# A change to a kernel

A Trainium2 kernel in raw Bass. Each change is traced through the code before it is run; then its result is given, and at the end why.

## The inputs

The reference program's inputs, by name, type and shape:

~~~text
x: float32 [16, 256, 256]
ctx_1024: float32 [16, 77, 256]
L0_xattn_sa_norm_w: float32 [256]
L0_xattn_sa_wq: float32 [256, 256]
L0_xattn_sa_wk: float32 [256, 256]
L0_xattn_sa_wv: float32 [256, 256]
L0_xattn_sa_wo: float32 [256, 256]
L0_xattn_ca_norm_w: float32 [256]
L0_xattn_ca_wq: float32 [256, 256]
L0_xattn_ca_wk: float32 [256, 256]
L0_xattn_ca_wv: float32 [256, 256]
L0_xattn_ca_wo: float32 [256, 256]
L0_xattn_mlp_norm_w: float32 [256]
L0_xattn_w_gate: float32 [256, 1024]
L0_xattn_w_up: float32 [256, 1024]
L0_xattn_w_down: float32 [1024, 256]
L1_xattn_norm1_w: float32 [256]
L1_xattn_norm1_b: float32 [256]
L1_xattn_norm2_w: float32 [256]
L1_xattn_norm2_b: float32 [256]
L1_xattn_norm3_w: float32 [256]
L1_xattn_norm3_b: float32 [256]
L1_xattn_gamma1: float32 [256]
L1_xattn_gamma2: float32 [256]
L1_xattn_fc1_w: float32 [4, 256]
L1_xattn_fc1_b: float32 [4]
L1_xattn_fc2_w: float32 [256, 4]
L1_xattn_fc2_b: float32 [256]
~~~

## The kernel

This version passes the check below. Parts that the changes do not touch are left out, as marked.

~~~python
from contextlib import ExitStack
import concourse.bass as bass
from concourse import mybir
F32 = mybir.dt.float32
F32R = mybir.dt.float32r
ALU = mybir.AluOpType
ACT = mybir.ActivationFunctionType
AX_X = mybir.AxisListType.X
P = 128
B, T, D = 16, 256, 256
SKV = 77
SKV2 = SKV + 1
NH, HD = 16, 16
INNER = 1024
FC = 4
C = D // P
QT = T // P
M = INNER // P
PAIRS = 4
RMS_EPS = 1e-6
LN_EPS = 1e-5
HEAD_SCALE = HD ** -0.5
L1_SCALE = D ** -0.5
PARTS = ((0, 0), (0, 1), (1, 0))
ATTN_W = ["sa_wq", "sa_wk", "sa_wv", "sa_wo", "ca_wq", "ca_wk", "ca_wv", "ca_wo"]
# ... lines 26 to 32 stand in the diff
    """,
    "act": """
        hi.6@-2 cT.ca@0 aT.sa@0 o.ca.1@-1 hi.7@-2 ws.0@5 v.ca@0 s2e@-3 aT.ca@-1 ws.1@5 nXT@-2 p2T@-3 norm.mlp@-1 h1@0 norm.ca@0 T.mlp@-1 v.sa@1 T.ca@0
        norm.sa@2 ws.10@1 gu.0@-1 gu.1@-1 maxT.sa@1 hi.0@-1 qk.ca@0 hi.1@-1 gu.2@-1 E.sa.0@1 E.sa.1@1 gu.3@-1 ws.2@5 nFT@-2 ws.5@3 hi.2@-1 E.sa.2@1 E.sa.3@1
        ws.3@4 hi.3@-1 E.sa.4@1 sce@-2 gu.4@-1 E.sa.5@1 o.sa.0@1 gu.5@-1 E.sa.6@1 pT@-2 hi.4@-1 E.sa.7@1 h4@-2 ws.4@4 hi.5@-1 ws.7@2 T.sa@2 ws.8@2 maxT.ca@0
        f2@-2 gu.6@-1 o.sa.1@1 qk.sa@2 E.ca.0@0 gu.7@-1 ws.6@3 E.ca.1@0 nCT@-2 E.ca.2@0 ws.9@2 E.ca.3@0 o.ca.0@0
    """,
    "dve": """
        oT.sa@0 gu.7@-2 cT.ca@0 aT.sa@0 s2@-3 wo.sa@0 oT.ca@-1 S.sa.0@1 p2T@-3 ws.1@4 aT.ca@-1 dn@-2 S.sa.1@1 wo.ca@-1 S.sa.2@1 S.sa.3@1 ms.mlp@-1 S.sa.4@1
        xn.mlp@-1 ws.2@4 ms.ca@0 S.sa.5@1 pv2@-3 ws.3@4 ws.4@4 ws.0@5 T.mlp@-1 xn.ca@0 S.sa.6@1 S.sa.7@1 maxsplit.sa@1 T.ca@0 lnstat.nf@-2 gu.0@-1 out@-3
        ws.9@1 gu.1@-1 qk.ca@0 lncen.nf@-2 gu.2@-1 gu.3@-1 ws.10@1 sc@-2 ms.sa@2 scn@-2 ws.5@4 gu.4@-1 S.ca.0@0 S.ca.1@0 ws.6@2 gu.5@-1 ws.7@2 xn.sa@2
        S.ca.2@0 S.ca.3@0 maxsplit.ca@0 lnstat.nx@-1 T.sa@2 lnstat.nc@-2 ws.8@2 lncen.nx@-1 gu.6@-1 qk.sa@2 lncen.nc@-2
    """,
    "pe": """
        pv.ca.0@-1 s2@-3 cT.ca@0 aT.sa@0 pv.ca.1@-1 v.ca@0 wo.sa@0 oT.ca@-1 dnp.5@-2 S.sa.0@1 nXT@-2 aT.ca@-1 dnp.6@-2 dnp.7@-2 S.sa.1@1 wo.ca@-1 S.sa.2@1
        p2T@-3 S.sa.3@1 S.sa.4@1 pv2@-3 S.sa.5@1 T.mlp@-1 v.sa@1 S.sa.6@1 S.sa.7@1 gu.0@-1 T.ca@0 gu.1@-1 maxT.sa@1 qk.ca@0 gu.2@-1 dnp.0@-1 E.sa.0@1 E.sa.1@1
        gu.3@-1 nFT@-2 dnp.1@-1 E.sa.2@1 E.sa.3@1 pv.sa.0@1 sc@-2 E.sa.4@1 gu.4@-1 E.sa.5@1 S.ca.0@0 pv.sa.1@1 gu.5@-1 S.ca.1@0 E.sa.6@1 pv.sa.2@1 pT@-2
        E.sa.7@1 S.ca.2@0 h4@-2 dnp.2@-1 S.ca.3@0 T.sa@2 pv.sa.3@1 f2@-2 maxT.ca@0 gu.6@-1 qk.sa@2 dnp.3@-1 E.ca.0@0 gu.7@-1 E.ca.1@0 oT.sa@1 nCT@-2 dnp.4@-1
        E.ca.2@0 E.ca.3@0
# ... lines 52 to 67 left out
RINGS = {
    "ring": (2, users("pe", lambda s: s[0] in ("qk", "v", "wo", "cT", "maxT", "S", "E", "oT", "aT") or s[0] == "T" and s[1] != "mlp")),
    "mring": (2, users("pe", lambda s: s[0] in MRING_STEPS or s == ("T", "mlp"))),
    "od": (1, users("pe", lambda s: s[0] == "pv" and s[2] % (QT if s[1] == "sa" else 1) == 0)),
    "probs": (2, users("act", lambda s: s[0] == "E" and s[2] % 2 == 0)),
    "xn": (1, users("act", lambda s: s[0] == "norm" and s[1] != "mlp")),
    "hT": (1, users("act", lambda s: s[0] == "T" and s[1] != "mlp")),
    "qkT": (1, users("act", lambda s: s[0] == "qk")),
    "mT": (1, users("act", lambda s: s[0] == "maxT")),
# ... lines 77 to 82 left out
        self.sem, self.per = sem, per
    def at(self, n, j):
        return n * self.per + j
def not_first(n, back=1):
    return not isinstance(n, int) or n >= back
def at_first(n):
    return isinstance(n, int) and n == 0
def build(nc, x, ctx, w, vecs, norm_w, fc1t, fc1b, fc2t, fc2b, out):
    st = ExitStack()
    with st:
        def sb(name, shape, dt=F32):
            return st.enter_context(nc.sbuf_tensor(name, shape, dt))
        def sem(name):
            return st.enter_context(nc.semaphore(name))
        def sig(name, per):
            return Signal(sem(name), per)
        wt = {n: [sb(f"{n}_{p}", [P, C, D], F32R) for p in ("hi", "lo")] for n in ATTN_W}
        for n in ("gate", "up"):
            wt[n] = [sb(f"{n}_{p}", [P, C, INNER], F32R) for p in ("hi", "lo")]
        wt["down"] = [sb(f"down_{p}", [P, M, D], F32R) for p in ("hi", "lo")]
        W_ORDER = ATTN_W + ["gate", "up", "down"]
        normw = sb("normw", [P, 9, C])
        NORM_AT = {"sa": 0, "ca": 1, "mlp": 2}
        bc = sb("bc", [P, len(ROWS), D])
        FOLDED = {"sa_wq": "sa", "sa_wk": "sa", "sa_wv": "sa", "ca_wq": "ca", "gate": "mlp", "up": "mlp"}
        fc1t_sb = sb("fc1t_sb", [P, C, FC])
        fc1b_sb = sb("fc1b_sb", [FC, 1])
        fc2_sb = sb("fc2_sb", [FC + 1, D])
        ident = sb("ident", [P, P])
        half_neg = sb("half_neg", [P, QT])
        x_sb = sb("x_sb", [P, QT, D])
        x_res = sb("x_res", [P, QT, D])
        ctx_sb = sb("ctx_sb", [SKV, D])
        h1 = sb("h1", [P, QT, D])
        h1_ca = sb("h1_ca", [P, QT, D])
        h2 = sb("h2", [P, QT, D])
# ... lines 119 to 121 left out
        xn_a = sb("xn_a", [P, QT, D])
        xn_m = sb("xn_m", [P, QT, D])
        hT_a = [sb(f"hT_a_{p}", [P, C, T], F32R) for p in ("hi", "lo")]
        hT_m = [sb(f"hT_m_{p}", [P, C, T], F32R) for p in ("hi", "lo")]
        cT = [sb(f"cT_{p}", [P, C, SKV2], F32R) for p in ("hi", "lo")]
        qkT = sb("qkT", [P, C, 4, T], F32R)
        KW = {"sa": T, "ca": SKV2}
        qT = qkT[:, :, 0:2, :]
        kT = {t: qkT[:, :, 2:4, 0:KW[t]] for t in KW}
        SLOTS = 2 * PAIRS
# ... lines 132 to 145 stand in the diff
        atT = [sb(f"atT_{p}", [P, C, T], F32R) for p in ("hi", "lo")]
        hid = sb("hid", [P, 2, T])
        HID = 3
        hidT = [sb(f"hidT_{p}", [P, HID, T], F32R) for p in ("hi", "lo")]
        ctx_l = sb("ctx_l", [SKV, 1, D])
        buf = [sb(f"l1_buf{i}", [P, QT, D]) for i in range(5)]
        h3 = sb("h3", [P, QT, D])
        cross = buf[0]
        nF, nC, sp2 = buf[1], buf[2], buf[3]
        t1 = buf[3]
        nFT = nCT = p2T = buf[4]
        o_sb = sb("o_sb", [P, QT, D])
# ... lines 158 to 179 left out
        ring = [st.enter_context(nc.psum_tensor(f"ring{i}", [P, 2, 512], F32)) for i in range(2)]
        down_ps = st.enter_context(nc.psum_tensor("down_ps", [P, QT, D], F32))
        od = st.enter_context(nc.psum_tensor("od", [P, 2, T], F32))
        mring = [st.enter_context(nc.psum_tensor(f"mring{i}", [P, 512], F32)) for i in range(2)]
        W_GROUPS = {"sa_in": ("sa_wq", "sa_wk"), "sa_out": ("sa_wv", "sa_wo"), "ca": ("ca_wq", "ca_wk", "ca_wv", "ca_wo"),
# ... lines 185 to 189 left out
        s_wlo = sem("weights_lo")
        s_cset = sem("const_set")
        s_vset = sem("const_vector_set")
        s_bcmm = sem("rows_broadcast_mm")
        s_bc = sem("rows_broadcast")
        s_fold = sem("rows_folded")
        x_in = sig("x_in", 16)
        xr_in = sig("x_res_in", 16)
        c_in = sig("ctx_in", 16)
# ... lines 199 to 212 stand in the diff
            S[k] = sig(k, per)
        for k, per in (("gu", M), ("tanh", M), ("ga", M), ("hid", M), ("hidhi", M), ("hidlo", M), ("dnp", M), ("h1", 1), ("h3", 1),
                       ("nFTmm", 1), ("nFT", C), ("nXTmm", 1), ("nXT", C), ("scmm", 1), ("lmx", 1), ("lnm", 1),
                       ("lp", QT), ("xf", 1), ("lrec", 1), ("lpn", QT), ("pTmm", 1), ("lpT", 1), ("h4", 1), ("g5", 1),
                       ("f2", 1), ("cross", 1), ("nCTmm", 1), ("nCT", C), ("s2", 1), ("smx", 1), ("snm", 1),
                       ("sp2", QT), ("srec", 1), ("p2Tmm", 1), ("p2T", 1), ("pv2", 1), ("t1", QT), ("base", 4), ("o", 1)):
            S[k] = sig(k, per)
        for t, (_, q) in LN.items():
            for k, per in (("stat", 2 * q + 1), ("rs", 1), ("cen", q)):
# ... lines 222 to 227 left out
        def freed(ring, step):
# ... lines 229 to 233 left out
                         "sc": (S["xf"], 1), "pT": (S["lpT"], 1), "h4": (S["g5"], 1), "f2": (S["cross"], 1),
                         "nCT": (S["nCT"], C), "s2": (S["sp2"], QT), "p2T": (S["p2T"], 1), "pv2": (S["t1"], QT)}[name]]
            return {
                "ring": lambda: [{"T": lambda: (S[tag, "lo"], 1), "qk": lambda: (S[tag, "qklo"], 2), "v": lambda: (S[tag, "vz"], 1),
                                  "S": lambda: (S[tag, "mx"], (k + 1) * (1 if tag == "sa" else 2)),
                                  "E": lambda: (S[tag, "exp"], k + 1), "wo": lambda: (S[tag, "res"], 1),
                                  "cT": lambda: (S["cTlo"], 1), "maxT": lambda: (S[tag, "mT"], 1),
                                  "oT": lambda: (S[tag, "at"], 1), "aT": lambda: (S[tag, "atlo"], 1)}[name]()],
                "od": lambda: [(S[tag, "o"], k // (QT if tag == "sa" else 1) + 1)],
# ... lines 243 to 250 stand in the diff
            }[ring]()
        def tile_of(ring, step):
            tiles, used = RINGS[ring]
            return [u for u, _ in used].index(step) % tiles
        def before(ring, step, n):
            tiles, used = RINGS[ring]
            k = [u for u, _ in used].index(step)
            same = [i for i in range(len(used)) if (i - k) % tiles == 0]
            for i, wrap in [(i, 0) for i in reversed(same) if i < k] + [(i, 1) for i in reversed(same)]:
# ... lines 260 to 268 left out
        ring_tile = lambda step: ring[tile_of("ring", step)]
        mring_tile = lambda step: mring[tile_of("mring", step)]
        SPLIT = {t: (hT_m if t == "mlp" else hT_a) for t in NORM_AT}
        XN = {"sa": xn_a, "ca": xn_a, "mlp": xn_m}
        NORM_SRC = {"sa": x_sb, "ca": h1_ca, "mlp": h2}
        def wait_norm_source(eng, tag, n):
            if tag == "sa":
                eng.wait_ge(x_in.sem, x_in.at(n, 16))
            elif tag == "ca":
                eng.wait_ge(S["h1"].sem, S["h1"].at(n, 1))
            else:
                eng.wait_ge(S["ca", "res"].sem, S["ca", "res"].at(n, 1))
        def norm_tile(tag):
            return mring_tile(("T", "mlp"))[:] if tag == "mlp" else ring_tile(("T", tag))[:, 0, :]
# ... lines 283 to 285 left out
            tiles = QT if tag == "sa" else 1
            return k // (2 * tiles), (k // 2) % tiles, 2 * (k % 2), k // 2
        def granule(g, tag):
            return probs[:, tile_of("probs", ("E", tag, 2 * g))]
        def run(eng, engine, todo):
            def one(it):
                for (name, *args), ahead in STEPS[engine]:
                    n = it + ahead
                    if not isinstance(n, int) or 0 <= n < B:
                        todo[name](n, *args)
            for it in range(-MAX_AHEAD, FIRST):
                one(it)
            with eng.Fori(FIRST, LAST) as it:
                one(it)
            for it in range(LAST, B - MIN_AHEAD):
                one(it)
        block = st.enter_context(nc.Block())
        @block.sync
        def _(sp):
            x_v = x.rearrange("b (q p) d -> b p q d", p=P)
            o_v = out.rearrange("b (q p) d -> b p q d", p=P)
            sp.dma_start(x_sb[:], x_v[0]).then_inc(x_in.sem, 16)
            sp.dma_start(normw[:].rearrange("p n c -> p (n c)"), norm_w).then_inc(s_small, 16)
            for k in range(0, len(ROWS), QT):
                sp.dma_start(buf[k // QT][0:1, :, :], vecs[k:k + QT, :].rearrange("(o n) d -> o n d", o=1)).then_inc(s_small, 16)
            sp.dma_start(fc1t_sb[:], fc1t.rearrange("(c p) h -> p c h", p=P)).then_inc(s_small, 16)
            sp.dma_start(fc1b_sb[:], fc1b.rearrange("(h o) -> h o", o=1)).then_inc(s_small, 16)
            sp.dma_start(fc2_sb[0:FC, :], fc2t).then_inc(s_small, 16)
            sp.dma_start(fc2_sb[FC:FC + 1, :], fc2b.rearrange("(o d) -> o d", o=1)).then_inc(s_small, 16)
            sp.dma_start(ctx_sb[:], ctx[0]).then_inc(c_in.sem, 16)
            def load_w(n, k):
                if at_first(n):
                    name = W_ORDER[k]
                    if STAGE_AFTER[k]:
                        sp.wait_ge(s_wlo, C * STAGE_AFTER[k])
                    sp.dma_start(stage_of(k).rearrange("p (c n) -> p c n", n=w[name].shape[1]),
                                 w[name].rearrange("(c p) n -> p c n", p=P)).then_inc(s_w[name][0], 16)
            def load_x(n):
                if not isinstance(n, int) or n > 0:
                    sp.wait_ge(S["sa", "xn"].sem, S["sa", "xn"].at(n - 1, QT))
                    sp.dma_start(x_sb[:], x_v[n]).then_inc(x_in.sem, 16)
            def load_res(n):
                if not_first(n):
                    sp.wait_ge(S["sa", "res"].sem, S["sa", "res"].at(n - 1, 1))
                sp.dma_start(x_res[:], x_v[n]).then_inc(xr_in.sem, 16)
            def load_ctx(n):
                if not isinstance(n, int) or n > 0:
                    sp.wait_ge(S["cTmm"].sem, S["cTmm"].at(n - 1, 1))
                    sp.dma_start(ctx_sb[:], ctx[n]).then_inc(c_in.sem, 16)
            def load_ctx_l(n):
                if not_first(n):
                    sp.wait_ge(S["nXTmm"].sem, S["nXTmm"].at(n - 1, 1))
                sp.dma_start(ctx_l[:, 0, :], ctx[n]).then_inc(cl_in.sem, 16)
# ... lines 339 to 372 stand in the diff
            nc.gpsimd.memset(ident[:], 0.0).then_inc(s_cset, 1)
# ... lines 374 to 381 stand in the diff
                nc.gpsimd.memset(cT[p][:, :, SKV:SKV2].bitcast(F32), 0.0).then_inc(s_cset, 1)
            def rstds(n, tag):
                pool.wait_ge(S[tag, "ms"].sem, S[tag, "ms"].at(n, 1))
                nc.gpsimd.tensor_tensor(rstd[tag][:], ms[tag][:], half_neg[:], ALU.pow).then_inc(S[tag, "rstd"].sem, 1)
            def hid_lo(n, m):
                pool.wait_ge(S["hidhi"].sem, S["hidhi"].at(n, m + 1))
                nc.gpsimd.tensor_tensor(hidT[1][:, m % HID, :], hid[:, m % 2, :], hidT[0][:, m % HID, :].bitcast(F32), ALU.subtract).then_inc(S["hidlo"].sem, 1)
            def lnstat(n, tag):
                r, tiles = LN[tag]
                pool.wait_ge(S[tag, "stat"].sem, S[tag, "stat"].at(n, 2 * tiles + 1))
                nc.gpsimd.tensor_tensor(rs[tag][:], ve[tag][:], half_neg[0:r, 0:tiles], ALU.pow).then_inc(S[tag, "rs"].sem, 1)
            def base_F(n):
                pool.wait_ge(S["nFTmm"].sem, S["nFTmm"].at(n, 1))
                nc.gpsimd.tensor_tensor(nF[:], nF[:], row("n2w"), ALU.mult).then_inc(S["base"].sem, 1)
                pool.wait_ge(S["base"].sem, S["base"].at(n, 1))
                nc.gpsimd.tensor_tensor(nF[:], nF[:], row("n2b"), ALU.add).then_inc(S["base"].sem, 1)
            def base_cross(n):
                pool.wait_ge(S["nc", "cen"].sem, S["nc", "cen"].at(n, QT))
                nc.gpsimd.tensor_tensor(cross[:], cross[:], row("g2"), ALU.mult).then_inc(S["base"].sem, 1)
# ... lines 401 to 403 left out
            nc.gpsimd.tensor_tensor(bc[:, 4, :], bc[:, 4, :], bc[:, 5, :], ALU.mult).then_inc(s_fold, 1)
            pool.wait_ge(s_fold, 1)
            nc.gpsimd.tensor_tensor(bc[:, 2:4, :], bc[:, 2:4, :], bc[:, 4, :].unsqueeze(1).to_broadcast([P, QT, D]), ALU.mult).then_inc(s_fold, 1)
# ... lines 407 to 409 left out
            row = lambda name: bc[:, ROWS.index(name), :].unsqueeze(1).to_broadcast([P, QT, D])
            run(pool, "pool", {"ms": rstds, "hi": hid_lo, "lnstat": lnstat, "bF": base_F, "bC": base_cross})
        @block.scalar
        def _(act):
            act.wait_ge(s_small, 16 * N_SMALL)
            act.wait_ge(s_bcmm, 1)
            for b in range(2):
                rows = min(4, len(ROWS) - 4 * b)
                nc.scalar.activation(bc[:, 4 * b:4 * b + rows, :], ring[b][:].rearrange("p b (r d) -> p (b r) d", d=D)[:, 0:rows, :], ACT.Copy).then_inc(s_bc, 1)
            def split_w(n, k):
                if at_first(n):
# ... lines 421 to 423 left out
                    if name in FOLDED:
                        for c in range(C):
                            nc.scalar.activation(wt[name][0][:, c, :], staged[:, c, :], ACT.Copy,
                                                 scale=normw[:, NORM_AT[FOLDED[name]], c:c + 1]).then_inc(s_whi, 1)
                    else:
                        nc.scalar.activation(wt[name][0][:], staged, ACT.Copy).then_inc(s_whi, C)
            def h1_for_ca(n):
                act.wait_ge(S["sa", "res"].sem, S["sa", "res"].at(n, 1))
                if not_first(n):
                    act.wait_ge(S["ca", "res"].sem, S["ca", "res"].at(n - 1, 1))
                nc.scalar.activation(h1_ca[:], h1[:], ACT.Copy).then_inc(S["h1"].sem, 1)
# ... lines 435 to 443 left out
            def transposed(n, tag):
                act.wait_ge(S[tag, "T"].sem, S[tag, "T"].at(n, 1))
# ... lines 446 to 449 left out
                nc.scalar.activation(SPLIT[tag][0][:].rearrange("p c t -> p (c t)"), norm_tile(tag), ACT.Copy).then_inc(S[tag, "hi"].sem, 1)
            def ctx_transposed(n, tag):
                act.wait_ge(S["cTmm"].sem, S["cTmm"].at(n, 1))
                if not_first(n):
                    act.wait_ge(S["ca", "qkmm"].sem, S["ca", "qkmm"].at(n - 1, 1))
                    act.wait_ge(S["ca", "vmm"].sem, S["ca", "vmm"].at(n - 1, 1))
                ps = ring_tile(("cT", "ca"))[:, 0, 0:C * SKV].rearrange("p (c t) -> p c t", c=C)
                nc.scalar.activation(cT[0][:, :, 0:SKV], ps, ACT.Copy).then_inc(S["cThi"].sem, 1)
            def qk(n, tag):
                act.wait_ge(S[tag, "qkmm"].sem, S[tag, "qkmm"].at(n, 1))
                ps = ring_tile(("qk", tag))
                kw = T if tag == "sa" else SKV2
                reuse(act, "qkT", ("qk", tag), n)
                if not_first(n):
                    act.wait_ge(S[tag, "S"].sem, S[tag, "S"].at(n - 1, 1))
                nc.scalar.activation(qT[:, :, 0, :], ps[:, 0, :].rearrange("p (c t) -> p c t", c=C), ACT.Copy).then_inc(S[tag, "qkhi"].sem, 1)
                nc.scalar.activation(kT[tag][:, :, 0, :], ps[:, 1, 0:C * kw].rearrange("p (c t) -> p c t", c=C), ACT.Copy).then_inc(S[tag, "qkhi"].sem, 1)
            def v(n, tag):
                act.wait_ge(S[tag, "vmm"].sem, S[tag, "vmm"].at(n, 1))
                rows_, tiles = (P, QT) if tag == "sa" else (SKV, 1)
# ... lines 470 to 482 stand in the diff
                if k % 2 == 0:
                    reuse(act, "probs", ("E", tag, k), n)
                if k == 0 and at_first(n):
                    act.wait_ge(s_wlo, C * len(W_ORDER))
                rows_ = P if tag == "sa" else SKV
                nc.scalar.activation(granule(g, tag)[0:rows_, i0:i0 + 2, :, :].rearrange("p i h t -> p h i t"),
                                     ring_tile(("E", tag, k))[0:rows_].rearrange("p h (i t) -> p h i t", t=T),
                                     ACT.Exp, scale=HEAD_SCALE).then_inc(S[tag, "exp"].sem, 1)
            def out_heads(n, tag, c):
                act.wait_ge(S[tag, "pv"].sem, S[tag, "pv"].at(n, (QT if tag == "sa" else 1) * (c + 1)))
                if c == 0:
                    reuse(act, "oS", ("o", tag, 0), n)
                nc.scalar.activation(oS[:, c], od[:], ACT.Copy).then_inc(S[tag, "o"].sem, 1)
            def attended(n, tag):
                act.wait_ge(S[tag, "aT"].sem, S[tag, "aT"].at(n, 1))
                reuse(act, "atT", ("aT", tag), n)
                nc.scalar.activation(atT[0][:].rearrange("p c t -> p (c t)"), ring_tile(("aT", tag))[:, 0, :], ACT.Copy).then_inc(S[tag, "athi"].sem, 1)
# ... lines 500 to 506 left out
            def hid_hi(n, m):
# ... lines 508 to 512 left out
                nc.scalar.activation(hidT[0][:, m % HID, :], hid[:, m % 2, :], ACT.Copy).then_inc(S["hidhi"].sem, 1)
            def evacuate(signal, done, fill, dst, rows_, cols, after=None):
                def f(n):
# ... lines 516 to 518 left out
                    nc.scalar.activation(dst, mring_tile((fill,))[0:rows_, 0:cols], ACT.Copy).then_inc(S[done].sem, 1)
# ... lines 520 to 529 left out
            def sce(n):
# ... lines 531 to 534 left out
                nc.scalar.activation(xf[:], mring_tile(("sc",))[0:SKV, QT * SKV:QT * SKV + FC], ACT.Copy).then_inc(S["xf"].sem, 1)
# ... lines 536 to 546 left out
            run(act, "act", {"ws": split_w, "h1": h1_for_ca, "norm": norm, "T": transposed, "cT": ctx_transposed, "qk": qk, "v": v, "maxT": maxT, "E": exps, "o": out_heads, "aT": attended, "gu": gu, "hi": hid_hi,
# ... lines 548 to 550 left out
                      "f2": evacuate("f2", "cross", "f2", flat(cross), P, QT * D, ("base", 4)),
# ... lines 552 to 554 left out
        def _(dve):
# ... lines 556 to 558 left out
            def split_w(n, k):
                if at_first(n):
# ... lines 561 to 564 left out
                    if name in FOLDED:
                        for c in range(C):
                            nc.vector.scalar_tensor_tensor(out=lo[:, c, :], in0=staged[:, c, :], scalar=normw[:, NORM_AT[FOLDED[name]], c:c + 1],
                                                           in1=hi[:, c, :].bitcast(F32), op0=ALU.mult, op1=ALU.subtract).then_inc(s_wlo, 1)
                    else:
                        nc.vector.tensor_tensor(lo[:], staged, hi[:].bitcast(F32), ALU.subtract).then_inc(s_wlo, C)
            def meansq(n, tag):
                dve.wait_ge(S[tag, "ss"].sem, S[tag, "ss"].at(n, QT))
                nc.vector.tensor_scalar(ms[tag][:], ss[tag][:], 1.0 / D, RMS_EPS, ALU.mult, ALU.add).then_inc(S[tag, "ms"].sem, 1)
            def xn(n, tag):
                dve.wait_ge(S[tag, "rstd"].sem, S[tag, "rstd"].at(n, 1))
                wait_norm_source(dve, tag, n)
                for q in range(QT):
                    nc.vector.tensor_scalar(XN[tag][:, q, :], NORM_SRC[tag][:, q, :], rstd[tag][:, q:q + 1], None, ALU.mult).then_inc(S[tag, "xn"].sem, 1)
            def transposed(n, tag):
                dve.wait_ge(S[tag, "hi"].sem, S[tag, "hi"].at(n, 1))
                hi, lo = (t[:].rearrange("p c t -> p (c t)") for t in SPLIT[tag])
                nc.vector.tensor_tensor(lo, norm_tile(tag), hi.bitcast(F32), ALU.subtract).then_inc(S[tag, "lo"].sem, 1)
            def ctx_transposed(n, tag):
                dve.wait_ge(S["cThi"].sem, S["cThi"].at(n, 1))
                ps = ring_tile(("cT", "ca"))[:, 0, 0:C * SKV].rearrange("p (c t) -> p c t", c=C)
                nc.vector.tensor_tensor(cT[1][:, :, 0:SKV], ps, cT[0][:, :, 0:SKV].bitcast(F32), ALU.subtract).then_inc(S["cTlo"].sem, 1)
            def qk(n, tag):
                ps = ring_tile(("qk", tag))
                kw = T if tag == "sa" else SKV2
                if not_first(n):
                    dve.wait_ge(S[tag, "E"].sem, S[tag, "E"].at(n - 1, 8 if tag == "sa" else 4))
                dve.wait_ge(S[tag, "qkhi"].sem, S[tag, "qkhi"].at(n, 1))
                nc.vector.tensor_tensor(qT[:, :, 1, :], ps[:, 0, :].rearrange("p (c t) -> p c t", c=C), qT[:, :, 0, :].bitcast(F32), ALU.subtract).then_inc(S[tag, "qklo"].sem, 1)
                dve.wait_ge(S[tag, "qkhi"].sem, S[tag, "qkhi"].at(n, 2))
                nc.vector.tensor_tensor(kT[tag][:, :, 1, :], ps[:, 1, 0:C * kw].rearrange("p (c t) -> p c t", c=C),
                                        kT[tag][:, :, 0, :].bitcast(F32), ALU.subtract).then_inc(S[tag, "qklo"].sem, 1)
            def maxima(n, tag, k):
                dve.wait_ge(S[tag, "S"].sem, S[tag, "S"].at(n, k + 1))
                ps = ring_tile(("S", tag, k))
                if tag == "sa":
                    nc.vector.tensor_reduce(mx[tag][:, :, :, k].rearrange("p q h -> p h q"),
                                            ps[:].rearrange("p h (q t) -> p h q t", t=T), AX_X, ALU.max).then_inc(S[tag, "mx"].sem, 1)
# ... lines 603 to 616 stand in the diff
                nc.vector.reciprocal(rD[tag][:], heads[:, :, HD]).then_inc(S[tag, "rD"].sem, 1)
                dve.wait_ge(S[tag, "rD"].sem, S[tag, "rD"].at(n, 1))
                reuse(dve, "at", ("oT", tag), n)
                nc.vector.tensor_tensor(at[:].rearrange("p q (h d) -> p (q h) d", d=HD), heads[:, :, 0:HD],
                                        rD[tag][:].unsqueeze(2).to_broadcast([P, QT * NH, HD]), ALU.mult).then_inc(S[tag, "at"].sem, 1)
            def attended(n, tag):
                dve.wait_ge(S[tag, "athi"].sem, S[tag, "athi"].at(n, 1))
                hi, lo = (t[:].rearrange("p c t -> p (c t)") for t in atT)
                nc.vector.tensor_tensor(lo, ring_tile(("aT", tag))[:, 0, :], hi.bitcast(F32), ALU.subtract).then_inc(S[tag, "atlo"].sem, 1)
            def wo(n, tag):
# ... lines 627 to 632 left out
                if tag == "ca" and not_first(n):
                    dve.wait_ge(S["h3"].sem, S["h3"].at(n - 1, 1))
                ps = ring_tile(("wo", tag))[:, 0, :].rearrange("p (q d) -> p q d", q=QT)
                nc.vector.tensor_tensor(dst[:], src[:], ps, ALU.add).then_inc(S[tag, "res"].sem, 1)
            def gu(n, m):
                ps = mring_tile(("gu", m))
                dve.wait_ge(S["tanh"].sem, S["tanh"].at(n, m + 1))
                nc.vector.scalar_tensor_tensor(out=hid[:, m % 2, :], in0=hid[:, m % 2, :], scalar=1.0, in1=ps[:, 0:T], op0=ALU.add, op1=ALU.mult).then_inc(S["ga"].sem, 1)
                dve.wait_ge(S["ga"].sem, S["ga"].at(n, m + 1))
                nc.vector.scalar_tensor_tensor(out=hid[:, m % 2, :], in0=hid[:, m % 2, :], scalar=0.5, in1=ps[:, T:2 * T], op0=ALU.mult, op1=ALU.mult).then_inc(S["hid"].sem, 1)
# ... lines 643 to 663 left out
            def lncen(n, tag):
# ... lines 665 to 668 left out
                for q in range(tiles):
                    nc.vector.tensor_scalar(NRM[tag][:, q, :], src[:, q, :], mv[tag][:, q, 0:1], rs[tag][:, q:q + 1],
                                            ALU.subtract, ALU.mult).then_inc(S[tag, "cen"].sem, 1)
            def sc(n):
# ... lines 673 to 675 left out
                nc.vector.tensor_scalar(lnm[:], lmx[:], -L1_SCALE, None, ALU.mult).then_inc(S["lnm"].sem, 1)
            def scn(n):
# ... lines 678 to 680 left out
                for q in range(QT):
                    nc.vector.tensor_scalar(lp[:, q, :], lp[:, q, :], lrec[:, q:q + 1], None, ALU.mult).then_inc(S["lpn"].sem, 1)
            def s2(n):
# ... lines 684 to 686 left out
                nc.vector.tensor_scalar(snm[:], smx[:], -L1_SCALE, None, ALU.mult).then_inc(S["snm"].sem, 1)
# ... lines 688 to 690 left out
            def pv2(n):
                if at_first(n):
# ... lines 693 to 695 left out
                for q in range(QT):
                    nc.vector.scalar_tensor_tensor(out=t1[:, q, :], in0=mring_tile(("pv2",))[:, q * D:(q + 1) * D], scalar=srec[:, q:q + 1],
                                                   in1=bc[:, 2, :], op0=ALU.mult, op1=ALU.mult).then_inc(S["t1"].sem, 1)
# ... lines 699 to 704 left out
            run(dve, "dve", {"ws": split_w, "ms": meansq, "xn": xn, "T": transposed, "cT": ctx_transposed, "qk": qk, "S": maxima, "maxsplit": maxsplit,
                      "oT": normalise, "aT": attended, "wo": wo, "gu": gu, "dn": dn, "lnstat": lnstat, "lncen": lncen, "sc": sc, "scn": scn, "s2": s2, "p2T": s2_sum, "pv2": pv2, "out": out_})
        @block.tensor
        def _(pe):
# ... lines 709 to 711 left out
            for k in range(len(ROWS)):
                last = mm(ring[k // 4][:, (k // 2) % 2, (k % 2) * D:(k % 2 + 1) * D], ones_row, row_of(k), start=True, stop=True)
            last.then_inc(s_bcmm, 1)
            pe.wait_ge(s_bc, 2)
            pe.wait_ge(s_cset, 2)
            def weights(n, name):
                if at_first(n):
                    pe.wait_ge(s_wlo, C * (W_ORDER.index(name) + 1))
            def fill(n, *step):
                reuse(pe, "ring", step, n)
                return ring_tile(step)
# ... lines 723 to 725 left out
            def product(outs, left, right, chunks):
                total = len(PARTS) * chunks
                for k in range(total):
                    a, b = PARTS[k // chunks]
                    last = mm(outs, left(a, k % chunks), right(b, k % chunks), start=(k == 0), stop=(k == total - 1))
                return last
            def transposed(n, tag):
                pe.wait_ge(S[tag, "xn"].sem, S[tag, "xn"].at(n, QT))
                ps = mfill(n, "T", "mlp") if tag == "mlp" else fill(n, "T", tag)[:, 0, :]
                for c in range(C):
                    for q in range(QT):
                        last = nc.tensor.transpose(ps[:, c * T + q * P:c * T + (q + 1) * P], XN[tag][:, q, c * P:(c + 1) * P], ident[:])
                last.then_inc(S[tag, "T"].sem, 1)
            def ctx_transposed(n, tag):
                pe.wait_ge(c_in.sem, c_in.at(n, 16))
                ps = fill(n, "cT", "ca")
                for c in range(C):
                    last = nc.tensor.transpose(ps[:, 0, c * SKV:(c + 1) * SKV], ctx_sb[:, c * P:(c + 1) * P], ident[0:SKV, 0:SKV])
                last.then_inc(S["cTmm"].sem, 1)
            def qk(n, tag):
                pe.wait_ge(S[tag, "lo"].sem, S[tag, "lo"].at(n, 1))
# ... lines 747 to 753 stand in the diff
                src, kw = (hT_a, T) if tag == "sa" else (cT, SKV2)
                for m in range(C):
                    product(ps[:, 0, m * T:(m + 1) * T], lambda a, kc: wq[a][:, kc, m * P:(m + 1) * P], lambda b, kc: hT_a[b][:, kc, :], C)
                for m in range(C):
                    last = product(ps[:, 1, m * kw:(m + 1) * kw], lambda a, kc: wk[a][:, kc, m * P:(m + 1) * P], lambda b, kc: src[b][:, kc, :], C)
                last.then_inc(S[tag, "qkmm"].sem, 1)
            def v(n, tag):
                weights(n, f"{tag}_wv")
                ps = fill(n, "v", tag)
                wv = wt[f"{tag}_wv"]
                for q in range(QT if tag == "sa" else 1):
                    if tag == "sa":
                        last = product(ps[:, 0, q * D:(q + 1) * D], lambda a, kc: hT_a[a][:, kc, q * P:(q + 1) * P], lambda b, kc: wv[b][:, kc, :], C)
                    else:
                        last = product(ps[0:SKV, 0, 0:D], lambda a, kc: cT[a][:, kc, 0:SKV], lambda b, kc: wv[b][:, kc, :], C)
                last.then_inc(S[tag, "vmm"].sem, 1)
# ... lines 770 to 800 stand in the diff
                rows_, tiles = (P, QT) if tag == "sa" else (SKV, 1)
                c, kt = g // tiles, g % tiles
                pe.wait_ge(S[tag, "exp"].sem, S[tag, "exp"].at(n, 2 * (g + 1)))
                if g == 0:
                    pe.wait_ge(S[tag, "vz"].sem, S[tag, "vz"].at(n, 1))
                if kt == 0:
                    reuse(pe, "od", ("pv", tag, g), n)
                for half in range(2):
                    for i in range(PAIRS):
                        last = mm(od[32 * i:32 * i + 32, half, :], vz[tag][0:rows_, kt, 8 * c + 2 * i + half, :], granule(g, tag)[0:rows_, i, half, :],
                                  start=(kt == 0 and half == 0), stop=(kt == tiles - 1), tile_position=(0, 32 * i), skip_group_check=True)
                last.then_inc(S[tag, "pv"].sem, 1)
            def out_heads(n, tag):
                pe.wait_ge(S[tag, "o"].sem, S[tag, "o"].at(n, 2))
                ps = fill(n, "oT", tag)
                for c in range(C):
                    for half in range(2):
                        for q in range(QT):
                            k = 2 * c + half
                            last = nc.tensor.transpose(ps[:, q, k * P:(k + 1) * P], oS[:, c, half, q * P:(q + 1) * P], ident[:])
                last.then_inc(S[tag, "oT"].sem, 1)
            def attended(n, tag):
                pe.wait_ge(S[tag, "at"].sem, S[tag, "at"].at(n, 1))
                ps = fill(n, "aT", tag)
                for c in range(C):
                    for q in range(QT):
                        last = nc.tensor.transpose(ps[:, 0, c * T + q * P:c * T + (q + 1) * P], at[:, q, c * P:(c + 1) * P], ident[:])
                last.then_inc(S[tag, "aT"].sem, 1)
            def wo(n, tag):
# ... lines 830 to 833 left out
                for q in range(QT):
                    last = product(ps[:, 0, q * D:(q + 1) * D], lambda a, kc: atT[a][:, kc, q * P:(q + 1) * P], lambda b, kc: wt[f"{tag}_wo"][b][:, kc, :], C)
                last.then_inc(S[tag, "wo"].sem, 1)
            def gu(n, m):
# ... lines 838 to 841 left out
                for k, name in enumerate(("gate", "up")):
                    last = product(ps[:, k * T:(k + 1) * T], lambda a, kc: wt[name][a][:, kc, m * P:(m + 1) * P], lambda b, kc: hT_m[b][:, kc, :], C)
                last.then_inc(S["gu"].sem, 1)
            def dnp(n, m):
# ... lines 846 to 850 left out
                for q in range(QT):
                    for k, (a, b) in enumerate(PARTS):
                        last = mm(down_ps[:, q, :], hidT[a][:, m % HID, q * P:(q + 1) * P], wt["down"][b][:, m, :],
                                  start=(m == 0 and q == 0 and k == 0), stop=(m == M - 1 and k == len(PARTS) - 1), skip_group_check=True)
                last.then_inc(S["dnp"].sem, 1)
            def transposes(n, name, signal, src, tiles, rows_, cols):
                ps = mfill(n, name)
                for c in range(cols):
                    for q in range(tiles):
                        at0 = (c * tiles + q) * rows_
                        last = nc.tensor.transpose(ps[:, at0:at0 + rows_], src[:, q, c * P:(c + 1) * P], ident[0:rows_, 0:rows_])
# ... lines 862 to 878 left out
            def pT(n):
                pe.wait_ge(S["lpn"].sem, S["lpn"].at(n, QT))
                ps = mfill(n, "pT")
                for q in range(QT):
                    last = nc.tensor.transpose(ps[0:SKV, q * P:(q + 1) * P], lp[:, q, :], ident[:])
# ... lines 884 to 889 left out
            def f2(n):
                pe.wait_ge(S["g5"].sem, S["g5"].at(n, 1))
                ps = mfill(n, "f2")
                for q in range(QT):
                    last = mm(ps[:, q * D:(q + 1) * D], g5[:, q * P:(q + 1) * P], fc2_sb[:], start=True, stop=True)
# ... lines 895 to 908 left out
            def pv2(n):
                pe.wait_ge(S["p2T"].sem, S["p2T"].at(n, 1))
                ps = mfill(n, "pv2")
                for q in range(QT):
                    for kt in range(QT):
                        last = mm(ps[:, q * D:(q + 1) * D], p2T[:, kt, q * P:(q + 1) * P], nC[:, kt, :], start=(kt == 0), stop=(kt == QT - 1))
                last.then_inc(S["pv2"].sem, 1)
            run(pe, "pe", {"T": transposed, "cT": ctx_transposed, "qk": qk, "v": v, "S": scores, "maxT": maxT, "E": shifted,
                     "pv": pv, "oT": out_heads, "aT": attended, "wo": wo, "gu": gu, "dnp": dnp, "nFT": t_nF, "nXT": t_nX, "sc": sc, "pT": pT, "h4": h4, "f2": f2,
                     "nCT": t_nC, "s2": s2, "p2T": t_p2, "pv2": pv2})
def kernel(**inputs):
    import numpy as np
    import concourse.bacc as bacc
    from concourse.bass_utils import run_bass_kernel_spmd
    L0 = lambda n: np.ascontiguousarray(inputs[f"L0_xattn_{n}"])
    L1 = lambda n: np.ascontiguousarray(inputs[f"L1_xattn_{n}"])
    arrays = {
        "x": np.ascontiguousarray(inputs["x"]), "ctx": np.ascontiguousarray(inputs["ctx_1024"]),
        "vecs": np.stack([L1(n) for n in ("norm2_w", "norm2_b", "norm3_w", "norm3_b", "gamma1", "gamma2")]),
        "norm_w": np.ascontiguousarray(np.concatenate([L0(n).reshape(C, P) for n in ("sa_norm_w", "ca_norm_w", "mlp_norm_w")]
                                                     + [L1(n).reshape(C, P) for n in ("norm1_w", "norm1_b", "norm2_w", "norm2_b", "norm3_w", "norm3_b")]).T),
        "fc1t": np.ascontiguousarray(L1("fc1_w").T), "fc1b": L1("fc1_b"),
        "fc2t": np.ascontiguousarray(L1("fc2_w").T), "fc2b": L1("fc2_b"),
    }
    names = {n: n for n in ATTN_W} | {"gate": "w_gate", "up": "w_up", "down": "w_down"}
# ... lines 934 to 940 stand in the diff
    ap = {n: nc.dram_tensor(n, a.shape, mybir.dt.from_np(a.dtype), kind="ExternalInput").ap() for n, a in arrays.items()}
    out = nc.dram_tensor("out", (B, T, D), F32, kind="ExternalOutput").ap()
    build(nc, ap["x"], ap["ctx"], {n: ap[f"w_{n}"] for n in names}, ap["vecs"], ap["norm_w"], ap["fc1t"], ap["fc1b"],
          ap["fc2t"], ap["fc2b"], out)
    r = run_bass_kernel_spmd(nc, [arrays], core_ids=[0])
    return r.results[0]["out"]
~~~

## The check

Each version is built for the chip and then run in the instruction-level simulator with its race detector on. The run must end, and the outputs must be finite and agree with the reference within bounds. A version can fail by a data race, a semaphore race, a deadlock, NaN or inf, wrong values, a read of memory that it has not written, or a refusal by the build. The simulator fills memory that was never written with NaN and refuses most reads of bytes that still belong to an earlier tile.

## Change 1, to the kernel above

~~~diff
--- before.py
+++ after.py
@@ -26,7 +26,8 @@
 ROWS = ["n2w", "n2b", "n3w", "n3b", "g1", "g2"]
 ORDER = {
     "sp": """
-        mr.sa@1 ldr@1 pq.ca@0 wl.8@2 wl.4@4 wl.0@5 pk.ca@0 ldcl@-1 ldx@3 mr.ca@0 wl.7@3 ldc@1 wl.9@2 st@-3 wl.1@5 wl.2@5 wl.5@4 wl.3@5 pqk.sa@2 wl.6@4 wl.10@2
+        mr.sa@1 ldr@1 pq.ca@0 wl.8@2 wl.4@4 wl.0@5 pk.ca@0 ldcl@-1 ldx@3 mr.ca@0 wl.7@3 ldc@1 wl.9@2 st@-3 wl.1@5 wl.2@5 wl.5@4 wl.3@5 pqk.sa.0@2 pqk.sa.1@2
+        wl.6@4 wl.10@2
     """,
     "pool": """
         hi.0@-1 hi.1@-1 hi.2@-1 ms.sa@2 hi.3@-1 lnstat.nx@-1 hi.4@-1 hi.5@-1 lnstat.nc@-2 hi.6@-1 hi.7@-1 bF@-2 bC@-2 ms.mlp@0 ms.ca@1 lnstat.nf@-1
@@ -132,14 +133,16 @@
         qk_sa = sb("pk_sa", [P, SLOTS, 2, T], F32R)
         qpk = {"sa": qk_sa[:, :, 0, :], "ca": sb("qpk_ca", [P, SLOTS, T], F32R)}
         kpk = {"sa": qk_sa[:, :, 1, :], "ca": sb("kpk_ca", [P, SLOTS, SKV2], F32R)}
-        BANDS = len(PARTS)
-        ROWS_S, ROWS_E = 3 * HD, 3 * HD + 2
+        SLOT_AT = {"sa": lambda c, i: PAIRS * c + i, "ca": lambda c, i: C * i + c}
+        BAND = P // (2 * HD)
+        HALF = P // 2
+        MAX_ROW = HALF - 1
         vz = {"sa": sb("vz_sa", [P, QT, NH, 32]), "ca": sb("vz_ca", [P, 1, NH, 32])}
         GRANULES = 2
         probs = sb("probs", [P, GRANULES, PAIRS, 2, T])
         mx = {t: sb(f"mx_{t}", [P, QT, 2, SLOTS]) for t in KW}
-        nm = {t: sb(f"nm_{t}", [P, QT, 2, 2, SLOTS]) for t in KW}
-        mT = sb("mT", [4 * SLOTS, T], F32R)
+        nm = {t: sb(f"nm_{t}", [P, QT, 2, SLOTS]) for t in KW}
+        mT = sb("mT", [2 * SLOTS, T], F32R)
         oS = sb("oS", [P, C, 2, T])
         rD = {t: sb(f"rD_{t}", [P, QT * NH]) for t in KW}
         at = sb("at", [P, QT, D])
@@ -199,14 +202,14 @@
         cl_in = sig("ctx_l_in", 16)
         stored = sig("stored", 16)
         S = {}
-        PACKS = {"sa": 2 * BANDS, "ca": 4 * BANDS}
+        PACKS = {"sa": (3, 3), "ca": (6, 0)}
         for t in ("sa", "ca", "mlp"):
             for k, per in (("ss", QT), ("ms", 1), ("rstd", 1), ("xn", QT), ("T", 1), ("hi", 1), ("lo", 1)):
                 S[t, k] = sig(f"{t}_{k}", per)
         for t, fills in (("sa", 8), ("ca", 4)):
             for k, per in (("qkmm", 1), ("qkhi", 2), ("qklo", 2), ("vmm", 1), ("vz", 1),
-                           ("pqk", 16 * PACKS[t]), ("S", fills), ("mx", 8), ("nm", 2),
-                           ("maxT", 1), ("mT", 1), ("mr", 32), ("E", fills), ("exp", fills), ("pv", 4 if t == "sa" else 2), ("o", 2),
+                           ("pk0", 16 * PACKS[t][0]), ("pk1", 16 * PACKS[t][1]), ("S", fills), ("mx", 8), ("nm", 1),
+                           ("maxT", 1), ("mT", 1), ("mr", 16), ("E", fills), ("exp", fills), ("pv", 4 if t == "sa" else 2), ("o", 2),
                            ("oT", 1), ("rD", 1), ("at", 1), ("aT", 1), ("athi", 1), ("atlo", 1), ("wo", 1), ("res", 1)):
                 S[t, k] = sig(f"{t}_{k}", per)
         for k, per in (("cTmm", 1), ("cThi", 1), ("cTlo", 1)):
@@ -243,8 +246,8 @@
                 "probs": lambda: [(S[tag, "pv"], k // 2 + 1)],
                 "xn": lambda: [(S[tag, "T"], 1)],
                 "hT": lambda: [(S[tag, "qkmm"], 1), (S[tag, "vmm"], 1)] if tag == "sa" else [(S[tag, "qkmm"], 1)],
-                "qkT": lambda: [(S[tag, "pqk"], 16 * PACKS[tag])],
-                "mT": lambda: [(S[tag, "mr"], 32)],
+                "qkT": lambda: [(S[tag, "pk0"], 16 * PACKS[tag][0])] + ([(S[tag, "pk1"], 16 * PACKS[tag][1])] if tag == "sa" else []),
+                "mT": lambda: [(S[tag, "mr"], 16)],
                 "oS": lambda: [(S[tag, "oT"], 1)],
                 "at": lambda: [(S[tag, "aT"], 1)],
                 "atT": lambda: [(S[tag, "wo"], 1)],
@@ -339,34 +342,26 @@
             def store(n):
                 sp.wait_ge(S["o"].sem, S["o"].at(n, 1))
                 sp.dma_start(o_v[n], o_sb[:]).then_inc(stored.sem, 16)
-            def band(half, j):
-                r = 64 * half + j
-                return slice(r, r + BANDS * (HD - 1) + 1, BANDS)
-            def pack_qk(n, tag):
+            def pack_qk(n, tag, c):
                 if at_first(n):
                     sp.wait_ge(s_cset, 6)
                 sp.wait_ge(S[tag, "qklo"].sem, S[tag, "qklo"].at(n, 2))
-                for half in range(2):
-                    for j, parts in enumerate((slice(0, 3, 2), slice(0, 4, 3), slice(1, 3))):
-                        sp.dma_start(qk_sa[band(half, j)].bitcast(F32), qkT[:, half, parts, :].bitcast(F32)).then_inc(S[tag, "pqk"].sem, 16)
+                for j, parts in enumerate((slice(0, 3, 2), slice(0, 4, 3), slice(1, 3))):
+                    sp.dma_start(qk_sa[j:P:BAND, PAIRS * c:PAIRS * (c + 1)].bitcast(F32), qkT[:, c, parts, :].bitcast(F32)).then_inc(S[tag, f"pk{c}"].sem, 16)
             def pack_q(n, tag):
+                if at_first(n):
+                    sp.wait_ge(s_cset, 8)
                 sp.wait_ge(S[tag, "qklo"].sem, S[tag, "qklo"].at(n, 1))
-                for half in range(2):
-                    for j, part in enumerate((0, 0, 1)):
-                        sp.dma_start(qpk[tag][band(half, j)].bitcast(F32), qT[:, half, part, :].bitcast(F32)).then_inc(S[tag, "pqk"].sem, 16)
+                for j, part in enumerate((0, 0, 1)):
+                    sp.dma_start(qpk[tag][j:P:BAND].bitcast(F32), qT[:, :, part, :].bitcast(F32)).then_inc(S[tag, "pk0"].sem, 16)
             def pack_k(n, tag):
-                if at_first(n):
-                    sp.wait_ge(s_cset, 6)
                 sp.wait_ge(S[tag, "qklo"].sem, S[tag, "qklo"].at(n, 2))
-                for half in range(2):
-                    for j, part in enumerate((0, 1, 0)):
-                        sp.dma_start(kpk[tag][band(half, j)].bitcast(F32), kT[tag][:, half, part, :].bitcast(F32)).then_inc(S[tag, "pqk"].sem, 16)
-            def max_rows(n, tag):
+                for j, part in enumerate((0, 1, 0)):
+                    sp.dma_start(kpk[tag][j:P:BAND].bitcast(F32), kT[tag][:, :, part, :].bitcast(F32)).then_inc(S[tag, "pk0"].sem, 16)
+            def max_row(n, tag):
                 sp.wait_ge(S[tag, "mT"].sem, S[tag, "mT"].at(n, 1))
-                for half in range(2):
-                    r = 64 * half + ROWS_S
-                    sp.dma_start(qpk[tag][r:r + 2].bitcast(F32), mT[2 * SLOTS * half:2 * SLOTS * (half + 1), :].bitcast(F32)).then_inc(S[tag, "mr"].sem, 16)
-            run(sp, "sp", {"wl": load_w, "ldx": load_x, "ldr": load_res, "ldc": load_ctx, "ldcl": load_ctx_l, "st": store, "pqk": pack_qk, "pq": pack_q, "pk": pack_k, "mr": max_rows})
+                sp.dma_start(qpk[tag][MAX_ROW:P:HALF].bitcast(F32), mT[:].bitcast(F32)).then_inc(S[tag, "mr"].sem, 16)
+            run(sp, "sp", {"wl": load_w, "ldx": load_x, "ldr": load_res, "ldc": load_ctx, "ldcl": load_ctx_l, "st": store, "pqk": pack_qk, "pq": pack_q, "pk": pack_k, "mr": max_row})
             sp.wait_ge(stored.sem, stored.at(B - 1, 16))
         @block.gpsimd
         def _(pool):
@@ -374,8 +369,10 @@
             pool.wait_ge(s_cset, 1)
             nc.gpsimd.affine_select(out=ident[:], in_=ident[:], compare_op=ALU.not_equal, fill=1.0, base=0,
                                     pattern=[[-1, P]], channel_multiplier=1).then_inc(s_cset, 1)
-            nc.gpsimd.memset(qk_sa[:].bitcast(F32), 1.0).then_inc(s_cset, 1)
+            nc.gpsimd.memset(qpk["sa"][:].bitcast(F32), 0.0).then_inc(s_cset, 1)
+            nc.gpsimd.memset(kpk["sa"][:].bitcast(F32), 1.0).then_inc(s_cset, 1)
             nc.gpsimd.memset(vz["sa"][:, :, :, HD:32], 1.0).then_inc(s_cset, 1)
+            nc.gpsimd.memset(qpk["ca"][:].bitcast(F32), 0.0).then_inc(s_cset, 1)
             nc.gpsimd.memset(kpk["ca"][:].bitcast(F32), 1.0).then_inc(s_cset, 1)
             nc.gpsimd.memset(vz["ca"][:, :, :, HD:32], 1.0).then_inc(s_cset, 1)
             for p in range(2):
@@ -470,13 +467,13 @@
                 if not_first(n):
                     act.wait_ge(S[tag, "pv"].sem, S[tag, "pv"].at(n - 1, 2 * tiles))
                 else:
-                    act.wait_ge(s_cset, 6)
+                    act.wait_ge(s_cset, 8)
                 nc.scalar.activation(vz[tag][0:rows_].rearrange("p k h e -> p (k h) e")[:, :, 0:HD],
                                      ring_tile(("v", tag))[0:rows_, 0, 0:tiles * D].rearrange("p (h d) -> p h d", d=HD), ACT.Copy).then_inc(S[tag, "vz"].sem, 1)
             def maxT(n, tag):
                 act.wait_ge(S[tag, "maxT"].sem, S[tag, "maxT"].at(n, 1))
                 reuse(act, "mT", ("maxT", tag), n)
-                nc.scalar.activation(mT[:], ring_tile(("maxT", tag))[0:4 * SLOTS, 0, 0:T], ACT.Copy).then_inc(S[tag, "mT"].sem, 1)
+                nc.scalar.activation(mT[:], ring_tile(("maxT", tag))[0:2 * SLOTS, 0, 0:T], ACT.Copy).then_inc(S[tag, "mT"].sem, 1)
             def exps(n, tag, k):
                 act.wait_ge(S[tag, "E"].sem, S[tag, "E"].at(n, k + 1))
                 c, kt, i0, g = shifted_at(k, tag)
@@ -603,14 +600,11 @@
                 else:
                     for half in range(2):
                         v = ps[:, half, 0:2 * QT * SKV2].rearrange("p (i q t) -> p i q t", i=2, t=SKV2)[:, :, :, 0:SKV]
-                        nc.vector.tensor_reduce(mx[tag][:, :, half, 2 * k:2 * k + 2].rearrange("p q i -> p i q"),
+                        nc.vector.tensor_reduce(mx[tag][:, :, half, 2 * C * (k % 2) + k // 2:2 * C * (k % 2) + k // 2 + C + 1:C].rearrange("p q i -> p i q"),
                                                 v, AX_X, ALU.max).then_inc(S[tag, "mx"].sem, 1)
             def maxsplit(n, tag):
                 dve.wait_ge(S[tag, "mx"].sem, S[tag, "mx"].at(n, 8))
-                nc.vector.tensor_scalar(nm[tag][:, :, :, 0, :].bitcast(F32R), mx[tag][:], -1.0, None, ALU.mult).then_inc(S[tag, "nm"].sem, 1)
-                dve.wait_ge(S[tag, "nm"].sem, S[tag, "nm"].at(n, 1))
-                nc.vector.scalar_tensor_tensor(out=nm[tag][:, :, :, 1, :], in0=mx[tag][:], scalar=-1.0, in1=nm[tag][:, :, :, 0, :],
-                                               op0=ALU.mult, op1=ALU.subtract).then_inc(S[tag, "nm"].sem, 1)
+                nc.vector.tensor_scalar(nm[tag][:].bitcast(F32R), mx[tag][:], -1.0, None, ALU.mult).then_inc(S[tag, "nm"].sem, 1)
             def normalise(n, tag):
                 dve.wait_ge(S[tag, "oT"].sem, S[tag, "oT"].at(n, 1))
                 heads = ring_tile(("oT", tag)).rearrange("p q (h e) -> p (q h) e", e=32)
@@ -747,7 +741,7 @@
                 if tag == "ca":
                     pe.wait_ge(S["cTlo"].sem, S["cTlo"].at(n, 1))
                     if at_first(n):
-                        pe.wait_ge(s_cset, 8)
+                        pe.wait_ge(s_cset, 10)
                 weights(n, f"{tag}_wk")
                 ps = fill(n, "qk", tag)
                 wq, wk = wt[f"{tag}_wq"], wt[f"{tag}_wk"]
@@ -770,31 +764,33 @@
             def scores(n, tag, k):
                 c, i0, pairs = pair_head(k, tag)
                 if k == 0:
-                    pe.wait_ge(S[tag, "pqk"].sem, S[tag, "pqk"].at(n, 16 * PACKS[tag]))
+                    pe.wait_ge(S[tag, "pk0"].sem, S[tag, "pk0"].at(n, 16 * PACKS[tag][0]))
+                if tag == "sa" and k == 4:
+                    pe.wait_ge(S[tag, "pk1"].sem, S[tag, "pk1"].at(n, 16 * PACKS[tag][1]))
                 ps = fill(n, "S", tag, k)
                 kw = KW[tag]
                 for i in range(pairs):
                     for q in range(QT):
                         for half in range(2):
                             col = (i * QT + q) * kw
-                            slot, r = PAIRS * c + i0 + i, slice(64 * half, 64 * half + ROWS_S)
+                            slot, r = SLOT_AT[tag](c, i0 + i), slice(HALF * half, HALF * half + MAX_ROW)
                             last = mm(ps[:, half, col:col + kw], qpk[tag][r, slot, q * P:(q + 1) * P], kpk[tag][r, slot, :], start=True, stop=True)
                 last.then_inc(S[tag, "S"].sem, 1)
             def maxT(n, tag):
-                pe.wait_ge(S[tag, "nm"].sem, S[tag, "nm"].at(n, 2))
+                pe.wait_ge(S[tag, "nm"].sem, S[tag, "nm"].at(n, 1))
                 ps = fill(n, "maxT", tag)
                 for q in range(QT):
-                    last = nc.tensor.transpose(ps[0:4 * SLOTS, 0, q * P:(q + 1) * P], nm[tag][:, q].rearrange("p h a s -> p (h a s)"), ident[:])
+                    last = nc.tensor.transpose(ps[0:2 * SLOTS, 0, q * P:(q + 1) * P], nm[tag][:, q].rearrange("p h s -> p (h s)"), ident[:])
                 last.then_inc(S[tag, "maxT"].sem, 1)
             def shifted(n, tag, k):
                 c, kt, i0, g = shifted_at(k, tag)
                 if k == 0:
-                    pe.wait_ge(S[tag, "mr"].sem, S[tag, "mr"].at(n, 32))
+                    pe.wait_ge(S[tag, "mr"].sem, S[tag, "mr"].at(n, 16))
                 ps = fill(n, "E", tag, k)
                 rows_ = P if tag == "sa" else SKV
                 for u in range(2):
                     for half in range(2):
-                        slot, r = PAIRS * c + i0 + u, slice(64 * half, 64 * half + ROWS_E)
+                        slot, r = SLOT_AT[tag](c, i0 + u), slice(HALF * half, HALF * (half + 1))
                         last = mm(ps[0:rows_, half, u * T:(u + 1) * T], kpk[tag][r, slot, kt * P:kt * P + rows_], qpk[tag][r, slot, :], start=True, stop=True)
                 last.then_inc(S[tag, "E"].sem, 1)
             def pv(n, tag, g):
@@ -934,7 +930,7 @@
     for n, m in names.items():
         arrays[f"w_{n}"] = L0(m)
     for n in ("sa_wq", "sa_wk", "ca_wq", "ca_wk"):
-        arrays[f"w_{n}"] = np.ascontiguousarray(L0(n).reshape(D, NH // 2, 2, HD).transpose(0, 2, 3, 1).reshape(D, NH * HD))
+        arrays[f"w_{n}"] = np.ascontiguousarray(L0(n).reshape(D, C, PAIRS, 2, HD).transpose(0, 1, 3, 4, 2).reshape(D, NH * HD))
     for n in ("sa_wo", "ca_wo"):
         arrays[f"w_{n}"] = np.ascontiguousarray(L0(n).reshape(2, NH // 4, 2, HD, D).transpose(0, 2, 1, 3, 4).reshape(NH * HD, D))
     nc = bacc.Bacc("TRN2", target_bir_lowering=False, num_devices=1)
~~~

### Trace

1. Hunks in order.
 - `ORDER`, sp: `pqk.sa@2` becomes `pqk.sa.0@2 pqk.sa.1@2`.
 - Layout: `SLOT_AT`, `BAND`=128/32=4, `HALF`=64, `MAX_ROW`=63. `nm` shrinks to [P,2,2,8] and `mT` to [16,T].
 - Semaphores: `pqk` splits into `pk0`/`pk1`, `PACKS` becomes (3,3) and (6,0), `nm` counts 1, `mr` counts 16.
 - Ring releases `qkT` and `mT` follow these counts.
 - sp: `pack_qk` per chunk, `pack_q`, `pack_k`, `max_row`.
 - Pool: the setting of `qk_sa` becomes q=0.0 and k=1.0; `qpk["ca"]` gains a memset.
 - act: `s_cset` wait 6 to 8; `maxT` copies 16 rows.
 - DVE: ca slot indices in `mx`; `maxsplit` is one operation.
 - PE: `s_cset` 8 to 10; waits, slots and row slices in `scores`, `maxT`, `shifted`.
 - Host: new column order of the q and k weights.

2. Host order against the sa pack. `reshape(D, C, PAIRS, 2, HD).transpose(0, 1, 3, 4, 2)` puts head 8c+2i+half, element d at column 128c+64·half+4d+i. Chunk m=c of the projection therefore has partition p=64·half+4d+i in `qkT[:, c]`. The destination `qk_sa[j:P:BAND, PAIRS * c:PAIRS * (c + 1)]` is 32 partitions × 4 slots × 2 × T. In element order, source p=4r+i lands on partition 4r+j, slot 4c+i, with r=16·half+d. So half h, element d, part j is at row 64h+4d+j. For c=1, h=1, d=15, i=3: p=127, slot 7, rows 124, 125, 126. Source and destination both hold 128·2·256 elements. Part slices (0,2), (0,3), (1,2) give qhi·khi, qhi·klo, qlo·khi, the three terms of `PARTS`.

3. Does the ca pack use the same slot order? `qpk["ca"][j:P:BAND]` is [32,8,T]; the source `qT[:, :, part, :]` is [128,2,T], read in order r, i, c, t. The destination slot is 2i+c, and `"ca": lambda c, i: C * i + c` says the same. For k, [32,8,78] against [128,2,78] agrees too, with parts (0,1,0) against q's (0,0,1). Each side keeps partitions in dim 0, so the Trainium skill's warning in the DMA page about later dims that step partitions is not provoked by these written patterns. Source and destination differ in shape but not in count, as the old [16,8,2,T] from [128,2,T] did; the builder's treatment of that form is not printed. The new ca form is the same regrouping with a c dimension in place of the part dimension.

4. The unpacked rows. Packs write j=0,1,2, so rows 64h+4d+3 remain, 16 per half. `memset(qpk["sa"][:].bitcast(F32), 0.0)` and `kpk` at 1.0 fill them, and the ca pair has the same two memsets. `scores` reads rows 64h..64h+62: fifteen fill rows give 0·1=0 and row 63 is excluded. `shifted` reads all 64: row 63 gives mT·1, the other fill rows 0. All k fill rows stay 1.0, since no DMA writes them. Nothing unwritten is read, and row 63 left from iteration n-1 is never seen by `scores`.

5. `max_row`: `qpk[tag][MAX_ROW:P:HALF]` is partitions 63 and 127, [2,8,T], 16 rows of T. `maxT` transposes `nm[:, q]` as "(h s)", so mT row is 8h+s, landing on row 64h+63, slot s. One DMA, 16 increments; `mr` per 16, waited at 16, and the `mT` ring frees at 16. Those counts agree.

6. `s_cset` by hand: ident 1, affine 2, qpk sa 3, kpk sa 4, vz sa 5, qpk ca 6, kpk ca 7, vz ca 8, cT 9 and 10. `pack_qk` waits 6, which covers 3 and 4. `pack_q` waits 8, which covers 6 and 7. `pack_k` lost its wait: is kpk ca protected? The sp list has `pq.ca@0` before `pk.ca@0`, both at the same iteration, so the queue passes `s_cset` 8 first. act `v` waits 8 and needs 5 or 8; PE ca `qk` waits 10 for cT. PE's reading of ident waits 2, unchanged. Each protected memset is early enough in the Pool's increments. Consecutive Pool memsets are not a core barrier, but increments come with completion over all cores, and these buffers have no Pool-to-Pool reader.

7. Pack semaphores. sa: three DMAs on `pk0` and three on `pk1`, 48 each. `scores` waits 48 at k=0 and `pk1` at k==4. Whether k=4 is the first with c=1 depends on `pair_head`, whose body is left out; `mx[..., k]` for sa means one slot per fill, and the passing slot `PAIRS * c + i0 + i` then equals k, so k=4 is slot 4. k=0..3 reads slots 0..3 while `pk1` DMAs write 4..7: disjoint bytes. ca: 3+3 DMAs, 96 on `pk0`, per 96. `pk1` of ca has per 0 and no user.

8. Can increments of n+1 complete a wait of n? `pack_qk(n+1)` needs `qklo(n+1,2)`, and DVE `qk` first waits `E(n)` in full (8 or 4). PE issues E(n) after it has passed its pack waits for n. Only full totals are waited on, so DMA engines finishing in any order cannot confuse one. The same E wait orders the pack's overwrite of `qpk`/`kpk` after the last read by `shifted(n)`.

9. `qkT` reuse: sa frees by a list of two pairs, `pk0` and `pk1`, ca by `pk0` only. `hT` for sa was already a list of two pairs, so several pairs are an accepted form. act then overwrites qkT only after all six source reads.

10. ca maxima. With two pairs per fill, the old slots 2k, 2k+1 equal 4c+i0+i, so c=k//2 and i0=2(k%2). New slots: 2(i0+i)+c=4(k%2)+k//2+2i. The slice starts at 4(k%2)+k//2, stops at start+3, step 2. k=0: 0,2; k=1: 4,6; k=2: 1,3; k=3: 5,7. All eight are covered, the bound is 8, and eight `mx` increments arrive.

11. Does dropping the low part of the maximum hurt the values? `nm` is rounded once, and every key of one query and head receives the same shift. The denominator comes from the ones columns of `vz` times the same probs, so the shift cancels in `reciprocal` and multiply. The residue is only the rounding of the max, so exp cannot overflow. The write keeps `.bitcast(F32R)`, as before. nm's next write waits mx(n+1), behind S(n+1), which PE issues after maxT(n); matmuls complete in order.

12. Operand legality. K=63 and 64 start at partitions 0 and 64, allowed row positions; the two halves write `ps[:, half]`, different banks, so two row tiles do not share one bank. The stepped ca `mx` write is a free-dim step in SBUF. Space shrinks. The two added semaphores leave the visible total under the 256 on the core, of which some are reserved.

13. Deadlock: sp order is otherwise as before, the split steps are adjacent, and the new first waits depend only on Pool's unconditional memsets. No new cycle shows.

14. Forecast: no printed fault was met. The riskiest new access is `shifted`'s read of all 64 rows, closed by the 0.0 and 1.0 memsets with `sp.wait_ge(s_cset, 6)` ahead of the sa pack and `sp.wait_ge(s_cset, 8)` ahead of the ca pack. What remains uncertain is the builder's acceptance of the ca DMA shapes. The version is expected to pass.

Verdict before the run: it passes the check (chance of passing: 86 in 100).

### Result

The version passed the check.

## Why change 1 passed

A near version produced NaN or inf:

~~~text
NonfiniteError: dt.float32@ring0_set:[[1024, 77], [1, 1024]]_acted has 1518 nonfinite elements, 1.9252232142857144%
~~~

From that version to this one:

~~~diff
--- before.py
+++ after.py
@@ -601,5 +601,5 @@
                     for half in range(2):
                         v = ps[:, half, 0:2 * QT * SKV2].rearrange("p (i q t) -> p i q t", i=2, t=SKV2)[:, :, :, 0:SKV]
-                        nc.vector.tensor_reduce(mx[tag][:, :, half, 2 * k:2 * k + 2].rearrange("p q i -> p i q"),
+                        nc.vector.tensor_reduce(mx[tag][:, :, half, 2 * C * (k % 2) + k // 2:2 * C * (k % 2) + k // 2 + C + 1:C].rearrange("p q i -> p i q"),
                                                 v, AX_X, ALU.max).then_inc(S[tag, "mx"].sem, 1)
             def maxsplit(n, tag):
~~~

The place easiest to break is the ca slot order, because producer and consumer state it separately. `qpk[tag][j:P:BAND]` is filled from `qT[:, :, part, :]`, so pair i of chunk c lands in slot 2i+c, which `SLOT_AT` states as `C * i + c`. `maxima` has no such helper and must repeat the order in its slice. `2 * C * (k % 2) + k // 2` with step `C` gives slots 0,2, then 4,6, 1,3 and 5,7 for k=0 to 3, the slots that `scores` computes in those fills.

The near version kept `2 * k:2 * k + 2`. The maxima of slots 2, 4, 6, 1, 3 and 5 then went to positions 1, 2, 3, 4, 5 and 6; only 0 and 7 were right. Every `mx` entry was still written and counted, so no wait fails. `max_row` then placed another head's negated maximum in row 63 or 127, and `ACT.Exp` could receive a large positive argument. The message fits: it names `ring0` after an activation, with 77 partitions (SKV) and 1024 columns, and 1518 of 78848 elements is 1.925%. That it is the ca exponential overflowing is very likely; the message does not name the instruction.

The deciding rule comes from the code: each score's subtracted maximum must belong to its own head.

On a chip. No chip run of this version is shown, and a pass in the simulator leaves that open.

The trace in hindsight. The forecast was right. Step 10 decided it: it ran k=0 to 3 and found slots 0,2; 4,6; 1,3; 5,7, which recount correctly against `SLOT_AT` and step 3's 2i+c. Step 7 and step 10 rested on `pair_head`, whose body is left out; step 10 inferred c=k//2 and i0=2(k%2) from the old slot formula, and the pass agrees with that. The pass also settles step 14's doubt about the builder's acceptance of the ca DMA shapes.

To carry over. When a change permutes the slots of a packed buffer, list for each loop trip the slots written by the packing, the matmul and the reduction that feeds a later shift, since a left-over contiguous slice still fills every entry and satisfies every count.
